# A change to a kernel

A Trainium2 kernel in raw Bass. Each change is traced through the code before it is run; then its result is given, and at the end why.

## The inputs

The reference program's inputs, by name, type and shape:

~~~text
x: float32 [64, 128, 128]
adj: float32 [64, 128, 128]
L0_gnn_w_se: float32 [3, 128]
L0_gnn_b_se: float32 [3]
L0_gnn_conv1_w: float32 [128, 128, 1]
L0_gnn_bn1_g: float32 [128]
L0_gnn_bn1_b: float32 [128]
L0_gnn_bn1_m: float32 [128]
L0_gnn_bn1_v: float32 [128]
L0_gnn_conv2_w: float32 [128, 128, 17]
L0_gnn_bn2_g: float32 [128]
L0_gnn_bn2_b: float32 [128]
L0_gnn_bn2_m: float32 [128]
L0_gnn_bn2_v: float32 [128]
L0_gnn_w_msg: float32 [128, 128]
L0_gnn_b_msg: float32 [128]
L0_gnn_w_ih: float32 [384, 256]
L0_gnn_b_ih: float32 [384]
L0_gnn_w_hh: float32 [384, 128]
L0_gnn_b_hh: float32 [384]
L0_ffn_gamma: float32 [128]
L0_ffn_beta: float32 [128]
L0_ffn_Wr: float32 [128, 8]
L0_ffn_br: float32 [8]
L0_ffn_W1: float32 [8, 128, 256]
L0_ffn_b1: float32 [8, 256]
L0_ffn_W2: float32 [8, 256, 128]
L0_ffn_b2: float32 [8, 128]
L1_gnn_W_q: float32 [128, 128]
L1_gnn_W_k: float32 [128, 128]
L1_gnn_W_v: float32 [128, 128]
L1_gnn_W_e: float32 [8, 1]
L1_gnn_W_o: float32 [128, 128]
L1_ffn_ln1_w: float32 [128]
L1_ffn_ln2_w: float32 [128]
L1_ffn_wq: float32 [128, 128]
L1_ffn_wk: float32 [64, 128]
L1_ffn_wv: float32 [64, 128]
L1_ffn_wo: float32 [128, 128]
L1_ffn_router_w: float32 [8, 128]
L1_ffn_w1: float32 [8, 341, 128]
L1_ffn_w2: float32 [8, 128, 341]
L1_ffn_w3: float32 [8, 341, 128]
~~~

## The kernel

This version passes the check below. Parts that the changes do not touch are left out, as marked.

~~~python
from contextlib import ExitStack
import numpy as np
import concourse.bass as bass
from concourse import mybir
F32 = mybir.dt.float32
F32R = mybir.dt.float32r
BF16 = mybir.dt.bfloat16
ALU = mybir.AluOpType
ACT = mybir.ActivationFunctionType
AX = mybir.AxisListType
B, N, D = 64, 128, 128
GB = 4
NG = B // GB
W = GB * N
# ... lines 15 to 22 left out
COLS = ["bn1_g", "bn1_b", "bn1_m", "bn1_v", "bn2_g", "bn2_b", "bn2_m", "bn2_v",
        "bi_r", "bi_z", "bi_n", "bh_r", "bh_z", "bh_n", "gamma", "beta", "ln1", "ln2"]
COL = {n: i for i, n in enumerate(COLS)}
NCOL = len(COLS) + 2 * E
# ... lines 27 to 33 stand in the diff
    step(NG - 1, 1)
def rise(g, k, per):
    return g * per + (k + 1)
def reached(g, k, per):
# ... lines 38 to 49 stand in the diff
    return t.matmul(out, w_lo, x_hi, start=False, stop=stop)
def f(ap):
    return ap.bitcast(F32)
def four(ap):
    return ap.rearrange("p (b n) -> p b n", b=GB)
def along(ap, shape):
    return ap.unsqueeze(ap.ndim).to_broadcast(shape)
def layer_norm_stats(v, sg, x_sb, g, stats, mv):
    for b in range(GB):
        i = v.bn_stats(stats[:, b, 0:6], x_sb[:, bass.ds(GB * g + b, 1), :].rearrange("p a d -> p (a d)"))
    i.then_inc(sg["stats"], 1)
    m0, q0, m1, q1, msum, mdif, qsum = (stats[:, :, k] for k in (1, 2, 4, 5, 6, 7, 8))
    v.wait_ge(sg["stats"], g + 1)
# ... lines 63 to 67 left out
    v.tensor_scalar(mv[:, 0, :], msum, 0.5, None, ALU.mult).then_inc(sg["squared"], 1)
    v.wait_ge(sg["squared"], g + 1)
    v.scalar_tensor_tensor(mv[:, 1, :], qsum, 1.0 / D, mdif, ALU.mult, ALU.add).then_inc(sg["mean_var"], 1)
# ... lines 71 to 75 left out
def layer0_gnn(nc, io, x_sb, c):
    with ExitStack() as ctx:
        def sb(name, shape, dt=F32):
            return ctx.enter_context(nc.sbuf_tensor("g0_" + name, shape, dt))
        bank = [ctx.enter_context(nc.psum_tensor(f"g0_bank{i}", [128, W], F32)) for i in range(8)]
        p_back, p_conv, p_s, p_adjT, p_msg, p_r, p_z, p_hn = bank
        p_front, p_dist = p_s, p_s
# ... lines 83 to 95 left out
        stats, mv = sb("stats", [128, GB, 9]), sb("mv", [128, 2, GB])
        rstd = sb("rstd", [128, GB])
        xn = sb("xn", [128, GB, D])
        xc = sb("xc", [128, 2, W])
        xcb = sb("xcb", [128, 2, W])
        xc_hi, xc_lo = sb("xc_hi", [128, W], F32R), sb("xc_lo", [128, W], F32R)
# ... lines 102 to 104 left out
        s3, s3sq = sb("s3", [3, W]), sb("s3sq", [3, W])
        ex, am = sb("ex", [128, W]), sb("am", [128, W])
        msg_pre, msg = sb("msg_pre", [128, W]), sb("msg", [128, W])
        cv = sb("cv", [128, W])
        cv_hi, cv_lo = sb("cv_hi", [128, W], F32R), sb("cv_lo", [128, W], F32R)
        nmp_hi, nmp_lo = sb("nmp_hi", [128, W], F32R), sb("nmp_lo", [128, W], F32R)
        tr, tz = sb("tr", [128, W]), sb("tz", [128, W])
        hn, pre_n, nn = sb("hn", [128, W]), sb("pre_n", [128, W]), sb("nn", [128, W])
        dx, upd = sb("dx", [128, W]), sb("upd", [128, W])
# ... lines 114 to 120 stand in the diff
        def _(q):
            q.dma_start(small_raw[:, :], io["small0"]).then_inc(sg["weights"], 16)
            q.dma_start(w_msg[:, :], io["w_msg"]).then_inc(sg["weights"], 16)
            q.dma_start(b_msg[:, :], io["b_msg"]).then_inc(sg["weights"], 16)
# ... lines 125 to 138 left out
        def _(t):
            def transpose_in(g):
                t.wait_ge(sg["xn"], g + 1)
                if has(g - 1):
                    t.wait_ge(sg["ex"], g)
                for b in range(GB):
                    i = t.transpose(p_front[:, bass.ts(b, N)], xn[:, b, :], c["ident"][:, :])
                i.then_inc(sg["xT"], 1)
# ... lines 147 to 155 left out
            def step(g, par):
                t.wait_ge(sg["xc_hi"], g + 1)
                t.wait_ge(sg["xc_lo"], g + 1)
                if has(g - 1):
                    t.wait_ge(sg["cv"], g)
                mm3(t, p_conv[:, :], *w(0), xc_hi[:, :], xc_lo[:, :]).then_inc(sg["conv1"], 1)
                t.matmul(p_s[0:3, :], w_se[:, :], xc[:, par, :], start=True, stop=True).then_inc(sg["s_out"], 1)
# ... lines 163 to 181 left out
                mm3(t, p_hn[:, :], *w(9), xc_hi[:, :], xc_lo[:, :]).then_inc(sg["gates_x"], 1)
# ... lines 183 to 222 left out
        def _(a):
            def evacuate_in(g, par):
                a.wait_ge(sg["xT"], g + 1)
                if has(g - 2):
                    a.wait_ge(sg["zx"], g - 1)
                if has(g - 2):
                    a.wait_ge(sg["dx"], g - 1)
                a.activation(xc[:, par, :], p_front[:, :], ACT.Copy).then_inc(sg["xc"], 1)
                if has(g - 1):
                    a.wait_ge(sg["gates_x"], g)
                a.activation(xc_hi[:, :], p_front[:, :], ACT.Copy).then_inc(sg["xc_hi"], 1)
# ... lines 234 to 279 left out
        def _(v):
            def split_in(g, par):
                v.wait_ge(sg["xc"], g + 1)
                v.wait_ge(sg["xc_hi"], g + 1)
                if has(g - 1):
                    v.wait_ge(sg["gates_x"], g)
                v.tensor_tensor(xc_lo[:, :], xc[:, par, :], f(xc_hi[:, :]), ALU.subtract).then_inc(sg["xc_lo"], 1)
# ... lines 287 to 289 left out
            def front_norm(g):
                v.wait_ge(sg["mean_var"], g + 1)
                v.wait_ge(sg["rstd"], g + 1)
                if has(g - 1):
                    v.wait_ge(sg["xT"], g)
                normalise(v, x_sb, g, mv, rstd, xn).then_inc(sg["xn"], 1)
# ... lines 296 to 312 left out
            def add_back(g):
                v.wait_ge(sg["upT"], g + 1)
                xg = x_sb[:, bass.ds(GB * g, GB), :]
                v.tensor_tensor(xg, xg, four(p_back[:, :]), ALU.add).then_inc(sg["added"], 1)
# ... lines 317 to 356 left out
            v.tensor_tensor(bn1_scale, c["col"]("bn1_g"), tmp[:, 0:1], ALU.mult).then_inc(sg["prep_vec"], 1)
            v.tensor_tensor(bn2_scale, c["col"]("bn2_g"), tmp[:, 1:2], ALU.mult).then_inc(sg["prep_vec"], 1)
            v.wait_ge(sg["prep_vec"], 3)
            v.tensor_tensor(bn1_shift, c["col"]("bn1_m"), bn1_scale, ALU.mult)
            v.tensor_tensor(bn2_shift, c["col"]("bn2_m"), bn2_scale, ALU.mult).then_inc(sg["prep_vec"], 1)
            v.wait_ge(sg["prep_vec"], 4)
            v.tensor_tensor(bn1_shift, c["col"]("bn1_b"), bn1_shift, ALU.subtract)
            v.tensor_tensor(bn2_shift, c["col"]("bn2_b"), bn2_shift, ALU.subtract).then_inc(sg["prep_vec"], 1)
            v.tensor_tensor(half_br, c["col"]("bi_r"), c["col"]("bh_r"), ALU.add)
            v.tensor_tensor(half_bz, c["col"]("bi_z"), c["col"]("bh_z"), ALU.add).then_inc(sg["prep_vec"], 1)
            v.tensor_scalar(half_bhn, c["col"]("bh_n"), 0.5, None, ALU.mult).then_inc(sg["prep_vec"], 1)
# ... lines 368 to 383 left out
        def _(p):
            def front(g):
                p.wait_ge(sg["mean_var"], g + 1)
                p.tensor_tensor(rstd[:, :], mv[:, 1, :], c["ln_eps"][:, 0:GB], ALU.add).then_inc(sg["var_eps"], 1)
                p.wait_ge(sg["var_eps"], g + 1)
                p.tensor_tensor(rstd[:, :], rstd[:, :], c["minus_half"][:, 0:GB], ALU.pow).then_inc(sg["rstd"], 1)
            def shifted(g, par):
                p.wait_ge(sg["xc"], g + 1)
                if has(g - 2):
                    p.wait_ge(sg["cv"], g - 1)
                p.tensor_tensor(xcb[:, par, :], xc[:, par, :], bn2_shift.to_broadcast([128, W]), ALU.add).then_inc(sg["xcb"], 1)
            def gru_diff(g, par):
# ... lines 396 to 398 left out
                p.tensor_tensor(dx[:, :], xc[:, par, :], nn[:, :], ALU.subtract).then_inc(sg["dx"], 1)
# ... lines 400 to 405 left out
            p.tensor_scalar(tmp[:, 0:1], c["col"]("bn1_v"), LN_EPS, None, ALU.add)
            p.tensor_scalar(tmp[:, 1:2], c["col"]("bn2_v"), LN_EPS, None, ALU.add).then_inc(sg["prep_pool"], 1)
# ... lines 408 to 414 left out
def ranks(v, sem, g, base, per, logits, gt, eq, rank, tri):
# ... lines 416 to 418 left out
    v.tensor_tensor(eq, other, mine, ALU.is_equal).then_inc(sem, 1)
    v.wait_ge(sem, rise(g, base, per))
    v.tensor_tensor(eq, eq, tri, ALU.mult).then_inc(sem, 1)
    v.wait_ge(sem, rise(g, base + 1, per))
    v.tensor_tensor(gt, gt, eq, ALU.add).then_inc(sem, 1)
    v.wait_ge(sem, rise(g, base + 2, per))
    v.tensor_reduce(rank, gt, AX.X, ALU.add).then_inc(sem, 1)
def layer0_ffn(nc, io, x_sb, c):
    with ExitStack() as ctx:
        def sb(name, shape, dt=F32):
            return ctx.enter_context(nc.sbuf_tensor("f0_" + name, shape, dt))
        bank = [ctx.enter_context(nc.psum_tensor(f"f0_bank{i}", [128, W], F32)) for i in range(8)]
        p_h, p_wb, p_y, p_front, p_back = bank[0:2], bank[2:4], bank[4:6], bank[6], bank[7]
# ... lines 432 to 441 left out
        stats, mv, rstd = sb("stats", [128, GB, 9]), sb("mv", [128, 2, GB]), sb("rstd", [128, 4, GB])
        xn = sb("xn", [128, GB, D])
        xc = sb("xc", [128, W])
        xc_hi, xc_lo = sb("xc_hi", [128, 2, W], F32R), sb("xc_lo", [128, 2, W], F32R)
# ... lines 446 to 451 left out
        wT = sb("wT", [2 * E, 2, W], F32R)
        h, hw = sb("h", [128, 2, W]), sb("hw", [128, 4, W])
        h_hi, h_lo = sb("h_hi", [128, RING, W], F32R), sb("h_lo", [128, RING, W], F32R)
# ... lines 455 to 461 stand in the diff
        @block.sync
        def _(q):
            for dst, src in ((w1_raw, io["w1_0"]), (w2_raw, io["w2_0"]), (b2_raw, io["b2_0"]), (pick_raw, io["pick_0"]),
                             (w_route, io["w_route0"]), (b_route, io["b_route0"]), (tri, io["tri"])):
                q.dma_start(dst[:, :], src).then_inc(sg["weights"], 16)
            q.wait_ge(sg["weights"], 16 * 7)
        @block.tensor
        def _(t):
            def transpose_in(g):
                t.wait_ge(sg["xn"], g + 1)
                if has(g - 1):
                    t.wait_ge(sg["wT"], g)
                for b in range(GB):
                    i = t.transpose(p_front[:, bass.ts(b, N)], xn[:, b, :], c["ident"][:, :])
                i.then_inc(sg["xT"], 1)
            def route(g):
                t.wait_ge(sg["xc"], g + 1)
                t.wait_ge(sg["xc_hi"], g + 1)
# ... lines 480 to 507 left out
            def step(g, par):
                for k in range(C):
                    if k == 0:
                        t.wait_ge(sg["xc_hi"], g + 1)
                        t.wait_ge(sg["xc_lo"], g + 1)
# ... lines 513 to 515 left out
                    mm3(t, p_h[k % 2][:, :], w1_hi[:, bass.ts(k, 128)], w1_lo[:, bass.ts(k, 128)],
                        xc_hi[:, par, :], xc_lo[:, par, :]).then_inc(sg["h_out"], 1)
# ... lines 518 to 545 left out
        def _(a):
            def evacuate_in(g, par):
                a.wait_ge(sg["xT"], g + 1)
                if has(g - 1):
                    a.wait_ge(sg["logits_out"], g)
                a.activation(xc[:, :], p_front[:, :], ACT.Identity, bias=c["col"]("beta"), scale=c["col"]("gamma")).then_inc(sg["xc"], 1)
                if reached(g, -C - 1, C):
                    a.wait_ge(sg["h_out"], rise(g, -C - 1, C))
                a.activation(xc_hi[:, par, :], p_front[:, :], ACT.Identity, bias=c["col"]("beta"),
                             scale=c["col"]("gamma")).then_inc(sg["xc_hi"], 1)
# ... lines 556 to 600 left out
        def _(v):
            def front_norm(g):
                v.wait_ge(sg["rstd_step"], rise(g, RSTD - 1, RSTD))
                if has(g - 1):
                    v.wait_ge(sg["xT"], g)
                normalise(v, x_sb, g, mv, rstd[:, 3, :], xn).then_inc(sg["xn"], 1)
            def split_in(g, par):
                v.wait_ge(sg["xc"], g + 1)
                v.wait_ge(sg["xc_hi"], g + 1)
                v.tensor_tensor(xc_lo[:, par, :], xc[:, :], f(xc_hi[:, par, :]), ALU.subtract).then_inc(sg["xc_lo"], 1)
# ... lines 611 to 641 left out
            def add_back(g):
                v.wait_ge(sg["yT"], g + 1)
                xg = x_sb[:, bass.ds(GB * g, GB), :]
                v.tensor_tensor(xg, xg, four(p_back[:, :]), ALU.add).then_inc(sg["added"], 1)
# ... lines 646 to 671 left out
            v.tensor_copy(b2_hi[:, :], b2_raw[:, :]).then_inc(sg["hi"], 1)
            v.wait_ge(sg["hi"], 1)
            v.tensor_tensor(w1_lo[:, :], w1_raw[:, :], f(w1_hi[:, :]), ALU.subtract).then_inc(sg["split"], 1)
            v.tensor_tensor(w2_lo[:, :], w2_raw[:, :], f(w2_hi[:, :]), ALU.subtract).then_inc(sg["split"], 1)
            v.tensor_tensor(b2_lo[:, :], b2_raw[:, :], f(b2_hi[:, :]), ALU.subtract).then_inc(sg["split"], 1)
# ... lines 677 to 685 left out
        def _(p):
            def front(g):
                double_norm_scale(p, sg, g, mv, rstd, c, RSTD, c["ln_eps"])
            def remainder(g, k):
# ... lines 690 to 692 left out
                p.tensor_tensor(h_lo[:, k % RING, :], hw[:, k % 4, :], f(h_hi[:, k % RING, :]),
                                ALU.subtract).then_inc(sg["h_lo"], 1)
# ... lines 695 to 701 left out
def double_norm_scale(p, sg, g, mv, rstd, c, per, eps2):
# ... lines 703 to 706 left out
    tt(rstd[:, 0, :], mv[:, 1, :], c["ln_eps"][:, 0:GB], ALU.add).then_inc(step, 1)
# ... lines 708 to 712 left out
    tt(rstd[:, 1, :], rstd[:, 1, :], mv[:, 1, :], ALU.mult).then_inc(step, 1)
# ... lines 714 to 719 left out
def attention(nc, io, x_sb, x2_sb, c):
    rope = x2_sb is not None
    pre = "a1_" if rope else "a0_"
    H = 4 if rope else 8
    HD = D // H
    HALVES = H // 4
    U = GB * HALVES
    T_LAG, PV_LAG = (1, 2) if rope else (2, 3)
    with ExitStack() as ctx:
        def sb(name, shape, dt=F32):
            return ctx.enter_context(nc.sbuf_tensor(pre + name, shape, dt))
        bank = [ctx.enter_context(nc.psum_tensor(f"{pre}bank{i}", [128, W], F32)) for i in range(8)]
        p_s, p_t, p_o, p_front, p_x = bank[0:2], bank[2:4], bank[4:6], bank[6], bank[7]
        NPROJ = 4 if rope else 2
        VH = 2 if rope else 8
        proj_raw = sb("proj_raw", [128, NPROJ * D])
        proj_hi, proj_lo = sb("proj_hi", [128, NPROJ * D], F32R), sb("proj_lo", [128, NPROJ * D], F32R)
        w_v, w_o = sb("w_v", [128, VH * HD]), sb("w_o", [128, D])
# ... lines 738 to 749 stand in the diff
        inv = sb("inv", [128, 2, 2 * H])
        yn, yT = sb("yn", [128, GB, D]), sb("yT", [128, W])
        if rope:
            cos, sin = sb("cos", [128, N]), sb("sin", [128, N])
            causal_raw, causal = sb("causal_raw", [128, N]), sb("causal", [128, N], BF16)
            rot_a, rot_b, rot = sb("rot_a", [128, 2, W]), sb("rot_b", [128, 2, W]), sb("rot", [128, 2, W])
        else:
            w_edge = sb("w_edge", [128, H])
            adj = sb("adj", [128, 2, GB, N])
            masked = sb("masked", [128, 2, GB, N], BF16)
            edge, scores = sb("edge", [128, 2, W]), sb("scores", [128, 2, W])
# ... lines 761 to 767 stand in the diff
        loads += [(cos, io["cos"]), (sin, io["sin"]), (causal_raw, io["causal"])] if rope else [(w_edge, io["w_edge"])]
# ... lines 769 to 779 stand in the diff
            if rope and reached(g, u, U):
# ... lines 781 to 787 stand in the diff
                s.dma_start(dst[:, :], src).then_inc(sg["weights"], 16)
            def load(g, par):
                if not rope:
# ... lines 791 to 796 left out
            def blocks(g, par):
                s.wait_ge(sg["k_hi"], g + 1)
                s.wait_ge(sg["k_lo"], g + 1)
                if reached(g, -U - 1, U):
# ... lines 801 to 810 stand in the diff
                        s.wait_ge(sg["input"], rise(g, 15, 16))
                    load(g + 1, 1 - par)
                    blocks(g + 1, 1 - par)
            s.wait_ge(sg["zeroed"], 2)
# ... lines 815 to 817 left out
        @block.tensor
        def _(t):
            def transpose_in(g):
                t.wait_ge(sg["xn"], g + 1)
                if has(g - 1):
                    t.wait_ge(sg["v"], g)
# ... lines 824 to 830 stand in the diff
                elif not rope:
                    t.wait_ge(sg["q_lo"], g + 1)
                elif n == 1:
# ... lines 834 to 837 left out
                elif n == 2:
                    t.wait_ge(sg["proj_a"], rise(g, 0, 2))
                else:
# ... lines 841 to 855 stand in the diff
                b, half = divmod(u, HALVES)
                out = p_s[u % 2][:, :]
                if u == 0:
                    t.wait_ge(sg["q_hi"], g + 1)
                    t.wait_ge(sg["q_lo"], g + 1)
                    t.wait_ge(sg["kb"], rise(g, KB - 1, KB))
                    if not rope:
                        t.wait_ge(sg["masked"], g + 1)
                if reached(g, u - 2, U):
                    t.wait_ge(sg["exp"] if rope else sg["scores"], rise(g, u - 2, U))
# ... lines 866 to 873 stand in the diff
                for h in range(4):
                    i = t.transpose(p_t[u % 2][:, bass.ts(h, N)], probs[:, u % 2, bass.ts(h, N)], c["ident"][:, :])
                i.then_inc(sg["pT_out"], 1)
# ... lines 877 to 889 left out
            def turn_y(g):
# ... lines 891 to 895 left out
                for b in range(GB):
                    i = t.transpose(p_x[:, bass.ts(b, N)], yn[:, b, :], c["ident"][:, :])
                i.then_inc(sg["yT_out"], 1)
            def out_product(g):
                t.wait_ge(sg["yT"], g + 1)
# ... lines 901 to 913 stand in the diff
                    if u >= T_LAG:
                        turn(g, u - T_LAG)
                    elif has(g - 1):
                        turn(g - 1, u - T_LAG + U)
                    if u >= PV_LAG:
                        weigh(g, par, u - PV_LAG)
                    elif has(g - 1):
                        weigh(g - 1, 1 - par, u - PV_LAG + U)
                    for side, n in PE_PLAN[u]:
# ... lines 923 to 933 stand in the diff
                    turn(NG - 1, U - T_LAG + j)
                weigh(NG - 1, 1, U - PV_LAG + j)
            turn_y(NG - 1)
# ... lines 937 to 950 stand in the diff
                if rope:
                    a.wait_ge(sg["rot"], rise(g, 0, 2))
                    a.activation(q_hi[:, par, :], rot[:, 0, :], ACT.Copy).then_inc(sg["q_hi"], 1)
                else:
                    a.wait_ge(sg["proj"], rise(g, 0, 2))
                    a.activation(q_hi[:, par, :], p_front[:, :], ACT.Copy, scale=SCALE).then_inc(sg["q_hi"], 1)
            def k_head(g):
                if has(g - 1):
# ... lines 959 to 968 stand in the diff
                    a.wait_ge(sg["pv"], rise(g, -U - 1, U))
                a.activation(v_ones[:, par, :, :, 0:HD],
                             p_front[:, 0:GB * VH * HD].rearrange("p (b h d) -> p b h d", b=GB, h=VH),
                             ACT.Copy).then_inc(sg["v"], 1)
            def exponent(g, u):
# ... lines 974 to 976 left out
                src = p_s[u % 2][:, :] if rope else scores[:, u % 2, :]
# ... lines 978 to 981 left out
            def evacuate_turned(g, u):
# ... lines 983 to 985 left out
                a.activation(probsT[:, u % 2, :], p_t[u % 2][:, :], ACT.Copy).then_inc(sg["pT_a"], 1)
            def y_in(g):
# ... lines 988 to 990 left out
                a.activation(yT[:, :], p_x[:, :], ACT.Copy).then_inc(sg["yT"], 1)
            def step(g, par):
                for u in range(U):
                    exponent(g, u)
                    if on_act(u - T_LAG):
                        if u >= T_LAG:
# ... lines 997 to 1017 stand in the diff
                    evacuate_turned(NG - 1, u)
            y_in(NG - 1)
        @block.vector
        def _(v):
            def front_norm(g):
                v.wait_ge(sg["rstd_step"], rise(g, RSTD - 1, RSTD))
                if has(g - 1):
                    v.wait_ge(sg["xT"], g)
                if rope:
                    normalise(v, x_sb, g, mv, rstd[:, 0, :], x2_sb[:, bass.ds(GB * g, GB), :]).then_inc(sg["base"], 1)
                normalise(v, x_sb, g, mv, rstd[:, 3 if rope else 0, :], xn).then_inc(sg["xn"], 1)
            def front_q(g, par):
                if rope:
                    rotate(g, 0)
                else:
                    v.wait_ge(sg["q_hi"], g + 1)
                    v.scalar_tensor_tensor(q_lo[:, par, :], p_front[:, :], SCALE, f(q_hi[:, par, :]), ALU.mult,
                                           ALU.subtract).then_inc(sg["q_lo"], 1)
            def front_k(g):
                if rope:
# ... lines 1038 to 1044 stand in the diff
                    v.wait_ge(sg["rot"], rise(g - 1, 1, 2))
                scale = 1.0 if n else SCALE
                v.scalar_tensor_tensor(four(rot_a[:, n, :]), four(p_front[:, :]), scale,
                                       cos[:, :].unsqueeze(1).to_broadcast([128, GB, N]), ALU.mult, ALU.mult).then_inc(sg["proj_a"], 1)
                v.wait_ge(sg["proj"], rise(g, 2 * n + 1, 4))
                v.scalar_tensor_tensor(four(rot_b[:, n, :]), four(p_x[:, :]), scale,
                                       sin[:, :].unsqueeze(1).to_broadcast([128, GB, N]), ALU.mult, ALU.mult).then_inc(sg["proj_b"], 1)
            def mask(g, par):
                v.wait_ge(sg["input"], rise(g, 15, 16))
                if reached(g, -U - 1, U):
                    v.wait_ge(sg["s_out"], rise(g, -U - 1, U))
                v.tensor_scalar(masked[:, par, :, :], adj[:, par, :, :], 0.0, NEG, ALU.is_equal,
                                ALU.mult).then_inc(sg["masked"], 1)
            def unit(g, u):
                v.wait_ge(sg["s_out"], rise(g, u, U))
                if reached(g, u - 2, U):
                    v.wait_ge(sg["exp"], rise(g, u - 2, U))
                src = p_s[u % 2]
                if not rope:
# ... lines 1064 to 1066 left out
                    src = scores[:, u % 2, :]
                v.tensor_reduce(top[:, u % 2, :], four(src[:, :]), AX.X, ALU.max, negate=True).then_inc(sg["top"], 1)
# ... lines 1069 to 1073 left out
            def divide(g):
# ... lines 1075 to 1086 left out
            def add_back(g):
                v.wait_ge(sg["o_out"], g + 1)
                xg = (x2_sb if rope else x_sb)[:, bass.ds(GB * g, GB), :]
                if rope:
                    v.wait_ge(sg["base"], g + 1)
                v.tensor_tensor(xg, xg, four(p_x[:, :]), ALU.add).then_inc(sg["added"], 1)
            def step(g, par):
                for u in range(U):
                    unit(g, u)
                    if not on_act(u - T_LAG):
                        if u >= T_LAG:
# ... lines 1098 to 1125 stand in the diff
            v.tensor_copy(ident_bf[:, :], c["ident"][:, :])
            v.tensor_copy(proj_hi[:, :], proj_raw[:, :]).then_inc(sg["hi"], 1)
            v.wait_ge(sg["hi"], 1)
            v.tensor_tensor(proj_lo[:, :], proj_raw[:, :], f(proj_hi[:, :]), ALU.subtract).then_inc(sg["split"], 1)
            layer_norm_stats(v, sg, x_sb, 0, stats, mv)
            front_norm(0)
            if not rope:
# ... lines 1133 to 1138 stand in the diff
                    evacuate_turned(NG - 1, u)
            divide(NG - 1)
            add_back(NG - 1)
        @block.gpsimd
        def _(p):
            def scales(g):
                if rope:
                    double_norm_scale(p, sg, g, mv, rstd, c, RSTD, c["rms_eps"])
                else:
                    p.wait_ge(sg["mean_var"], g + 1)
# ... lines 1149 to 1158 stand in the diff
                    p.wait_ge(sg["input"], rise(g, 15, 16))
                if reached(g, u - 2, U):
                    p.wait_ge(sg["scores"], rise(g, u - 2, U))
                p.tensor_tensor(four(edge[:, u % 2, :]), adj[:, par, b, :].unsqueeze(1).to_broadcast([128, 4, N]),
                                w_edge[:, 4 * half:4 * half + 4].unsqueeze(2).to_broadcast([128, 4, N]),
                                ALU.mult).then_inc(sg["edge"], 1)
            def rotated(g, par, n):
                p.wait_ge(sg["proj_b"], rise(g, n, 2))
                if has(g - 1):
                    p.wait_ge(sg["k_lo"] if n else sg["q_lo"], g)
                if n:
                    if has(g - 1):
                        p.wait_ge(sg["k_hi"], g)
                else:
# ... lines 1173 to 1179 stand in the diff
            def step(g, par):
# ... lines 1181 to 1201 stand in the diff
def layer1_attention(nc, io, x_sb, x2_sb, c):
    attention(nc, io, x_sb, x2_sb, c)
def layer1_ffn(nc, io, x_sb, x2_sb, c):
    with ExitStack() as ctx:
        def sb(name, shape, dt=F32):
            return ctx.enter_context(nc.sbuf_tensor("f1_" + name, shape, dt))
        bank = [ctx.enter_context(nc.psum_tensor(f"f1_bank{i}", [128, W], F32)) for i in range(8)]
        p_gate, p_up, p_wb, p_y, p_front = bank[0:2], bank[2:4], bank[4:6], bank[6], bank[7]
# ... lines 1210 to 1218 left out
        stats, mv, rstd = sb("stats", [128, GB, 9]), sb("mv", [128, 2, GB]), sb("rstd", [128, GB])
        xn, xc = sb("xn", [128, GB, D]), sb("xc", [128, W])
        xc_hi, xc_lo = sb("xc_hi", [128, 2, W], F32R), sb("xc_lo", [128, 2, W], F32R)
# ... lines 1222 to 1230 left out
        sg = {n: ctx.enter_context(nc.semaphore("f1_" + n)) for n in """small raw0 raw1 hi split stats pairs squared mean_var rstd_step xn xT xc xc_hi
            xc_lo logits_out logits route shifted ex w_head w_cat wT_out wT gate up wb act gated h h_hi h_lo y_out y yT
            result stored residual""".split()}
        block = ctx.enter_context(nc.Block())
        ROUTE = 11
        @block.sync
        def _(q):
            q.dma_start(w_route[:, :], io["w_route1"]).then_inc(sg["small"], 16)
            q.dma_start(tri[:, :], io["tri"]).then_inc(sg["small"], 16)
            for n in range(8):
                src = (io["w1_1"], io["w3_1"], io["w2_1"], io["pick_1"])[n // 2]
                if n >= 2:
                    q.wait_ge(sg["split"], n - 1)
                q.dma_start(raw[0:src.shape[0], n % 2, :], src[:, bass.ts(n % 2, HALF)]).then_inc(
                    (sg["raw0"], sg["raw1"])[n % 2], 16)
            def step(g, par):
# ... lines 1247 to 1249 left out
                q.dma_start(io["out"][bass.ds(GB * g, GB), :, :].rearrange("b n d -> n b d"),
                            four(result[:, par, :])).then_inc(sg["stored"], 16)
            over_groups(q, step)
            q.wait_ge(sg["stored"], 16 * NG)
        @block.tensor
        def _(t):
            def transpose_in(g):
                t.wait_ge(sg["xn"], g + 1)
                if has(g - 1):
                    t.wait_ge(sg["wT"], g)
                if has(g - 2):
                    t.wait_ge(sg["result"], g - 1)
                for b in range(GB):
                    i = t.transpose(p_front[:, bass.ts(b, N)], xn[:, b, :], c["ident"][:, :])
                i.then_inc(sg["xT"], 1)
            def route(g):
                t.wait_ge(sg["xc"], g + 1)
                t.wait_ge(sg["xc_hi"], g + 1)
# ... lines 1268 to 1333 left out
        def _(a):
            def evacuate_in(g, par):
                a.wait_ge(sg["xT"], g + 1)
                if has(g - 1):
                    a.wait_ge(sg["logits_out"], g)
                a.activation(xc[:, :], p_front[:, :], ACT.Copy, scale=c["col"]("ln2")).then_inc(sg["xc"], 1)
                if reached(g, -NT - 1, NT):
                    a.wait_ge(sg["up"], rise(g, -NT - 1, NT))
                a.activation(xc_hi[:, par, :], p_front[:, :], ACT.Copy, scale=c["col"]("ln2")).then_inc(sg["xc_hi"], 1)
# ... lines 1343 to 1388 left out
        def _(v):
            def front_norm(g):
                v.wait_ge(sg["rstd_step"], rise(g, 3, 4))
                if has(g - 1):
                    v.wait_ge(sg["xT"], g)
                for b in range(GB):
                    i = v.tensor_scalar(xn[:, b, :], x2_sb[:, bass.ds(GB * g + b, 1), :].rearrange("p a d -> p (a d)"),
                                        rstd[:, b:b + 1], None, ALU.mult)
                i.then_inc(sg["xn"], 1)
# ... lines 1398 to 1401 left out
            def split_in(g, par):
                v.wait_ge(sg["xc"], g + 1)
                v.wait_ge(sg["xc_hi"], g + 1)
                v.tensor_tensor(xc_lo[:, par, :], xc[:, :], f(xc_hi[:, par, :]), ALU.subtract).then_inc(sg["xc_lo"], 1)
# ... lines 1406 to 1469 left out
            for n in range(6):
                hi, lo = ((w1_hi, w1_lo), (w3_hi, w3_lo), (w2_hi, w2_lo))[n // 2]
                cols = bass.ts(n % 2, HALF)
                v.wait_ge((sg["raw0"], sg["raw1"])[n % 2], 16 * (n // 2 + 1))
                v.tensor_copy(hi[:, cols], raw[:, n % 2, :]).then_inc(sg["hi"], 1)
# ... lines 1475 to 1490 left out
        def _(p):
            def scales(g):
                p.wait_ge(sg["mean_var"], g + 1)
                p.tensor_tensor(rstd[:, :], mv[:, 0, :], mv[:, 0, :], ALU.mult).then_inc(sg["rstd_step"], 1)
                p.wait_ge(sg["rstd_step"], rise(g, 0, 4))
                p.tensor_tensor(rstd[:, :], rstd[:, :], mv[:, 1, :], ALU.add).then_inc(sg["rstd_step"], 1)
                p.wait_ge(sg["rstd_step"], rise(g, 1, 4))
                p.tensor_tensor(rstd[:, :], rstd[:, :], c["rms_eps"][:, 0:GB], ALU.add).then_inc(sg["rstd_step"], 1)
                p.wait_ge(sg["rstd_step"], rise(g, 2, 4))
                p.tensor_tensor(rstd[:, :], rstd[:, :], c["minus_half"][:, 0:GB], ALU.pow).then_inc(sg["rstd_step"], 1)
# ... lines 1501 to 1511 left out
def constants(nc, ctx, io):
    def sb(name, shape, dt=F32):
        return ctx.enter_context(nc.sbuf_tensor(name, shape, dt))
# ... lines 1515 to 1517 left out
    with nc.Block() as block:
        @block.sync
        def _(q):
            q.dma_start(ident[:, :], io["ident"]).then_inc(loaded, 16)
            q.dma_start(cols[:, :], io["cols"]).then_inc(loaded, 16)
            q.wait_ge(loaded, 32)
        @block.gpsimd
        def _(p):
            p.memset(minus_half[:, :], -0.5)
            p.memset(ln_eps[:, :], LN_EPS)
            p.memset(rms_eps[:, :], RMS_EPS)
    def col(name):
# ... lines 1530 to 1532 left out
def program(nc, io):
    with ExitStack() as ctx:
        x_sb = ctx.enter_context(nc.sbuf_tensor("x_sb", [128, B, D], F32))
# ... lines 1536 to 1542 left out
def laid_out(a):
    A = {k: np.asarray(v) for k, v in a.items()}
    rows = lambda m: np.ascontiguousarray(m)
# ... lines 1546 to 1567 left out
def more(A, rows):
# ... lines 1569 to 1584 left out
    return {
# ... lines 1586 to 1592 left out
        "cos": rows(np.tile(np.cos(angle), (4, 1))), "sin": rows(np.tile(np.sin(angle) * sign, (4, 1))),
# ... lines 1594 to 1599 left out
def kernel(**inputs):
# ... lines 1601 to 1607 left out
    io["out"] = nc.dram_tensor("out", (B, N, D), F32, kind="ExternalOutput").ap()
# ... lines 1609 to 1611 left out
~~~

## The check

Each version is built for the chip and then run in the instruction-level simulator with its race detector on. The run must end, and the outputs must be finite and agree with the reference within bounds. A version can fail by a data race, a semaphore race, a deadlock, NaN or inf, wrong values, a read of memory that it has not written, or a refusal by the build. The simulator fills memory that was never written with NaN and refuses most reads of bytes that still belong to an earlier tile.

## Change 1, to the kernel above

~~~diff
--- before.py
+++ after.py
@@ -27,7 +27,7 @@
 def over_groups(eng, step):
     step(0, 0)
     step(1, 1)
-    with eng.Fori(2, NG - 2, 2) as g:
+    with eng.Fori(2, NG - 3, 2) as g:
         step(g, 0)
         step(g + 1, 1)
     step(NG - 2, 0)
@@ -38,12 +38,15 @@
     return not isinstance(g, int) or g * per + k >= 0
 def has(g):
     return not isinstance(g, int) or 0 <= g < NG
-def clear(nc, sg):
-    with nc.Block() as block:
-        @block.gpsimd
-        def _(p):
-            for sem in sg.values():
-                p.sem_clear(sem)
+def clear_behind(nc, sg):
+    def leave(failed, *_):
+        if not failed:
+            with nc.Block() as block:
+                @block.gpsimd
+                def _(p):
+                    for sem in sg.values():
+                        p.sem_clear(sem)
+    return leave
 def mm3(t, out, w_hi, w_lo, x_hi, x_lo, start=True, stop=True):
     t.matmul(out, w_hi, x_hi, start=start, stop=False)
     t.matmul(out, w_hi, x_lo, start=False, stop=False)
@@ -114,7 +117,7 @@
         sg = {n: ctx.enter_context(nc.semaphore("g0_" + n)) for n in """weights input prep_pool prep_vec split stats pairs squared mean_var var_eps rstd xn
             xT xc xc_hi xc_lo xcb conv1 h1 h1_hi h1_lo s_out s3 s3sq msg_out msg_pre msg adjT am gates_x dist ex
             conv2 cv cv_hi cv_lo nmp nmp_hi nmp_lo gates tr tz hn rn pre_n nn dx zx upd upT added""".split()}
-        ctx.callback(clear, nc, sg)
+        ctx.push(clear_behind(nc, sg))
         block = ctx.enter_context(nc.Block())
         n_weights = 6
         @block.sync
@@ -455,7 +458,7 @@
         y = sb("y", [128, W])
         sg = {n: ctx.enter_context(nc.semaphore("f0_" + n)) for n in """weights hi split stats pairs squared mean_var rstd_step xn xT xc xc_hi xc_lo
             logits_out logits route gap tanh_gap w_cat wT_out wT wb h_out h hw h_hi h_lo y_out y yT added""".split()}
-        ctx.callback(clear, nc, sg)
+        ctx.push(clear_behind(nc, sg))
         block = ctx.enter_context(nc.Block())
         RSTD = 7
         ROUTE = 10
@@ -738,12 +741,12 @@
         ident_bf = sb("ident_bf", [128, 128], BF16)
         stats, mv, rstd = sb("stats", [128, GB, 9]), sb("mv", [128, 2, GB]), sb("rstd", [128, 4, GB])
         xn = sb("xn", [128, GB, D])
-        xc = sb("xc", [128, W])
-        xc_hi, xc_lo = sb("xc_hi", [128, W], F32R), sb("xc_lo", [128, W], F32R)
+        xc = sb("xc", [128, 2, W])
+        xc_hi, xc_lo = sb("xc_hi", [128, 2, W], F32R), sb("xc_lo", [128, 2, W], F32R)
         q_hi, q_lo = sb("q_hi", [128, 2, W], F32R), sb("q_lo", [128, 2, W], F32R)
-        k_hi, k_lo = sb("k_hi", [128, W], F32R), sb("k_lo", [128, W], F32R)
-        kb_hi = sb("kb_hi", [128, 2, H, GB, N], F32R)
-        kb_lo = sb("kb_lo", [128, 2, H, GB, N], F32R)
+        k_split = sb("k_split", [128, 2, W], F32R)
+        k_hi, k_lo = k_split[:, 0, :], k_split[:, 1, :]
+        k_blocks = sb("k_blocks", [128, 2, 2, H, GB, N], F32R)
         v_ones = sb("v_ones", [128, 2, GB, VH, HD + 1])
         top = sb("top", [128, 2, 4])
         probs, probsT = sb("probs", [128, 2, W]), sb("probsT", [128, 2, W])
@@ -761,7 +764,7 @@
         sg = {n: ctx.enter_context(nc.semaphore(pre + n)) for n in """weights zeroed hi split input stats pairs squared mean_var rstd_step xn xT xc
             xc_hi xc_lo proj proj_a proj_b rot q_hi q_lo k_hi k_lo kb v_out v masked edge s_out scores top exp
             pT_out pT_v pT_a pv inv yn yT_out yT o_out added base""".split()}
-        ctx.callback(clear, nc, sg)
+        ctx.push(clear_behind(nc, sg))
         block = ctx.enter_context(nc.Block())
         loads = [(proj_raw, io["proj1"] if rope else io["proj0"]), (w_v, io["w_v1"] if rope else io["w_v0"]),
                  (w_o, io["w_o1"] if rope else io["w_o0"])]
@@ -769,11 +772,12 @@
         RSTD = 7 if rope else 2
         SCALE = float(np.float32(1.0 / np.sqrt(np.float32(HD))))
         if rope:
-            PE_PLAN = [[("front", 0)], [("front", 1), ("front", 2)], [("front", 3), ("front", 4), ("back", 0)],
-                       [("back", 1), ("front", 5)]]
+            PE_PLAN = [[("front", 0), ("front", 1)], [("front", 2), ("front", 3)], [("front", 4), ("back", 0)],
+                       [("in", 0), ("back", 1)]]
+            NORM, SPLIT, Q_AT, K_AT, V_AT, IN_AT, Y_AT, ADD_AT = 2, 3, 0, 1, 2, 3, 2, 3
         else:
-            PE_PLAN = [[], [("front", 0)], [], [("front", 1), ("back", 0)], [("back", 1), ("front", 2)], [],
-                       [("front", 3)], []]
+            PE_PLAN = [[("front", 0)], [("front", 1)], [], [("front", 2)], [("back", 0)], [("in", 0), ("back", 1)], [], []]
+            NORM, SPLIT, Q_AT, K_AT, V_AT, IN_AT, Y_AT, ADD_AT = 4, 6, 1, 2, 4, 6, 5, 6
         def on_act(u):
             return not rope and u % 2 == 1
         def turned(eng, g, u):
@@ -781,7 +785,7 @@
                 eng.wait_ge(sg["pT_v"], rise(g, u, U))
             if not rope and reached(g, u // 2, U // 2):
                 eng.wait_ge(sg["pT_a"] if on_act(u) else sg["pT_v"], rise(g, u // 2, U // 2))
-        KB = 32 * H
+        KB = 16 * H
         @block.sync
         def _(s):
             for dst, src in loads:
@@ -801,10 +805,10 @@
                     s.wait_ge(sg["s_out"], rise(g, -U - 1, U))
                 if has(g - 1):
                     s.wait_ge(sg["kb"], rise(g - 1, KB - 1, KB))
-                for src, dst in ((k_hi, kb_hi), (k_lo, kb_lo)):
-                    for h in range(H):
-                        rows = slice(HD * h, HD * h + HD)
-                        s.dma_start(f(dst[rows, par, h, :, :]), four(f(src[rows, :]))).then_inc(sg["kb"], 16)
+                for h in range(H):
+                    rows = slice(HD * h, HD * h + HD)
+                    s.dma_start(f(k_blocks[rows, par, :, h, :, :]),
+                                f(k_split[rows, :, :]).rearrange("p s (b n) -> p s b n", b=GB)).then_inc(sg["kb"], 16)
             def step(g, par):
                 if has(g + 1):
                     if not rope:
@@ -824,7 +828,7 @@
                 for b in range(GB):
                     i = t.transpose(p_front[:, bass.ts(b, N)], xn[:, b, :], c["ident"][:, :])
                 i.then_inc(sg["xT"], 1)
-            def project(g, n):
+            def project(g, par, n):
                 if n == 0:
                     t.wait_ge(sg["xc_hi"], g + 1)
                     t.wait_ge(sg["xc_lo"], g + 1)
@@ -841,15 +845,15 @@
                     t.wait_ge(sg["proj_b"], rise(g, 0, 2))
                 out = p_x if rope and n % 2 else p_front
                 mm3(t, out[:, :], proj_hi[:, bass.ts(n, D)], proj_lo[:, bass.ts(n, D)],
-                    xc_hi[:, :], xc_lo[:, :]).then_inc(sg["proj"], 1)
-            def values(g):
+                    xc_hi[:, par, :], xc_lo[:, par, :]).then_inc(sg["proj"], 1)
+            def values(g, par):
                 if rope:
                     t.wait_ge(sg["proj_a"], rise(g, 1, 2))
                 else:
                     t.wait_ge(sg["k_lo"], g + 1)
                 width = VH * HD
                 for b in range(GB):
-                    i = t.matmul(p_front[:, b * width:(b + 1) * width], xc[:, bass.ts(b, N)], w_v[:, :],
+                    i = t.matmul(p_front[:, b * width:(b + 1) * width], xc[:, par, bass.ts(b, N)], w_v[:, :],
                                  start=True, stop=True)
                 i.then_inc(sg["v_out"], 1)
             def score(g, par, u):
@@ -866,8 +870,8 @@
                 mask = causal[:, :] if rope else masked[:, par, b, :]
                 t.matmul(four(out), ident_bf[:, :], mask.unsqueeze(1).to_broadcast([128, 4, N]), start=True, stop=False)
                 heads, nodes = slice(4 * half, 4 * half + 4), bass.ts(b, N)
-                mm3(t, four(out), q_hi[:, par, nodes], q_lo[:, par, nodes], kb_hi[:, par, heads, b, :],
-                    kb_lo[:, par, heads, b, :], start=False).then_inc(sg["s_out"], 1)
+                mm3(t, four(out), q_hi[:, par, nodes], q_lo[:, par, nodes], k_blocks[:, par, 0, heads, b, :],
+                    k_blocks[:, par, 1, heads, b, :], start=False).then_inc(sg["s_out"], 1)
             def turn(g, u):
                 t.wait_ge(sg["exp"], rise(g, u, U))
                 turned(t, g, u - 2)
@@ -901,13 +905,11 @@
                 for b in range(GB):
                     i = t.matmul(p_x[:, bass.ts(b, N)], yT[:, bass.ts(b, N)], w_o[:, :], start=True, stop=True)
                 i.then_inc(sg["o_out"], 1)
-            def front(g, n):
-                if n == 0:
-                    transpose_in(g)
-                elif n <= NPROJ:
-                    project(g, n - 1)
+            def front(g, par, n):
+                if n < NPROJ:
+                    project(g, par, n)
                 else:
-                    values(g)
+                    values(g, par)
             def step(g, par):
                 for u in range(U):
                     score(g, par, u)
@@ -923,11 +925,15 @@
                         if side == "back" and has(g - 1):
                             (turn_y, out_product)[n](g - 1)
                         if side == "front" and has(g + 1):
-                            front(g + 1, n)
+                            front(g + 1, 1 - par, n)
+                        if side == "in" and has(g + 2):
+                            transpose_in(g + 2)
             t.wait_ge(sg["weights"], 16 * len(loads))
             t.wait_ge(sg["split"], 1)
-            for n in range(NPROJ + 2):
-                front(0, n)
+            transpose_in(0)
+            for n in range(NPROJ + 1):
+                front(0, 0, n)
+            transpose_in(1)
             over_groups(t, step)
             for j in range(PV_LAG):
                 if j < T_LAG:
@@ -937,14 +943,14 @@
             out_product(NG - 1)
         @block.scalar
         def _(a):
-            def evacuate_in(g):
+            def evacuate_in(g, par):
                 a.wait_ge(sg["xT"], g + 1)
                 if rope:
-                    a.activation(xc[:, :], p_front[:, :], ACT.Copy, scale=c["col"]("ln1")).then_inc(sg["xc"], 1)
-                    a.activation(xc_hi[:, :], p_front[:, :], ACT.Copy, scale=c["col"]("ln1")).then_inc(sg["xc_hi"], 1)
+                    a.activation(xc[:, par, :], p_front[:, :], ACT.Copy, scale=c["col"]("ln1")).then_inc(sg["xc"], 1)
+                    a.activation(xc_hi[:, par, :], p_front[:, :], ACT.Copy, scale=c["col"]("ln1")).then_inc(sg["xc_hi"], 1)
                 else:
-                    a.activation(xc[:, :], p_front[:, :], ACT.Copy).then_inc(sg["xc"], 1)
-                    a.activation(xc_hi[:, :], p_front[:, :], ACT.Copy).then_inc(sg["xc_hi"], 1)
+                    a.activation(xc[:, par, :], p_front[:, :], ACT.Copy).then_inc(sg["xc"], 1)
+                    a.activation(xc_hi[:, par, :], p_front[:, :], ACT.Copy).then_inc(sg["xc_hi"], 1)
             def q_head(g, par):
                 if reached(g, -U - 1, U):
                     a.wait_ge(sg["s_out"], rise(g, -U - 1, U))
@@ -959,10 +965,10 @@
                     a.wait_ge(sg["kb"], rise(g - 1, KB - 1, KB))
                 if rope:
                     a.wait_ge(sg["rot"], rise(g, 1, 2))
-                    a.activation(k_hi[:, :], rot[:, 1, :], ACT.Copy).then_inc(sg["k_hi"], 1)
+                    a.activation(k_hi, rot[:, 1, :], ACT.Copy).then_inc(sg["k_hi"], 1)
                 else:
                     a.wait_ge(sg["proj"], rise(g, 1, 2))
-                    a.activation(k_hi[:, :], p_front[:, :], ACT.Copy).then_inc(sg["k_hi"], 1)
+                    a.activation(k_hi, p_front[:, :], ACT.Copy).then_inc(sg["k_hi"], 1)
             def values(g, par):
                 a.wait_ge(sg["v_out"], g + 1)
                 if reached(g, -U - 1, U):
@@ -997,21 +1003,22 @@
                             evacuate_turned(g, u - T_LAG)
                         elif has(g - 1):
                             evacuate_turned(g - 1, u - T_LAG + U)
-                    if has(g - 1) and u == (2 if rope else 3):
+                    if has(g + 1):
+                        if u == Q_AT + rope:
+                            q_head(g + 1, 1 - par)
+                        if u == K_AT + rope:
+                            k_head(g + 1)
+                        if u == V_AT:
+                            values(g + 1, 1 - par)
+                    if has(g + 2) and u == IN_AT:
+                        evacuate_in(g + 2, par)
+                    if has(g - 1) and u == Y_AT:
                         y_in(g - 1)
-                    if has(g + 1):
-                        if u == (0 if rope else 1):
-                            evacuate_in(g + 1)
-                        if u == (2 if rope else 3):
-                            q_head(g + 1, 1 - par)
-                        if u == (3 if rope else 4):
-                            k_head(g + 1)
-                        if u == (3 if rope else 6):
-                            values(g + 1, 1 - par)
-            evacuate_in(0)
+            evacuate_in(0, 0)
             q_head(0, 0)
             k_head(0)
             values(0, 0)
+            evacuate_in(1, 1)
             over_groups(a, step)
             for u in range(U - T_LAG, U):
                 if on_act(u):
@@ -1038,7 +1045,7 @@
                     rotate(g, 1)
                 else:
                     v.wait_ge(sg["k_hi"], g + 1)
-                    v.tensor_tensor(k_lo[:, :], p_front[:, :], f(k_hi[:, :]), ALU.subtract).then_inc(sg["k_lo"], 1)
+                    v.tensor_tensor(k_lo, p_front[:, :], f(k_hi), ALU.subtract).then_inc(sg["k_lo"], 1)
             def rotate(g, n):
                 v.wait_ge(sg["proj"], rise(g, 2 * n, 4))
                 if has(g - 1):
@@ -1098,28 +1105,24 @@
                             evacuate_turned(g, u - T_LAG)
                         elif has(g - 1):
                             evacuate_turned(g - 1, u - T_LAG + U)
-                    if has(g + 1) and u == 0:
-                        layer_norm_stats(v, sg, x_sb, g + 1, stats, mv)
-                        front_norm(g + 1)
-                    if has(g + 1) and not rope:
-                        if u == 2:
+                    if has(g + 1):
+                        if u == Q_AT:
+                            front_q(g + 1, 1 - par)
+                        if u == K_AT:
+                            front_k(g + 1)
+                        if u == 3 and not rope:
                             mask(g + 1, 1 - par)
-                        if u == 3:
-                            front_q(g + 1, 1 - par)
-                        if u == 4:
-                            front_k(g + 1)
-                    if has(g + 1) and rope:
-                        if u == 1:
-                            front_q(g + 1, 1 - par)
-                        if u == 2:
-                            front_k(g + 1)
-                    if has(g - 1):
-                        if u == PV_LAG - 1:
-                            divide(g - 1)
-                        if u == (3 if rope else 5):
-                            add_back(g - 1)
+                    if has(g - 1) and u == PV_LAG - 1:
+                        divide(g - 1)
+                    if has(g + 2):
+                        if u == 0:
+                            layer_norm_stats(v, sg, x_sb, g + 2, stats, mv)
+                        if u == NORM:
+                            front_norm(g + 2)
+                    if has(g - 1) and u == ADD_AT:
+                        add_back(g - 1)
             v.memset(v_ones[:, :, :, :, HD:HD + 1], 1.0)
-            v.memset(f(kb_hi[:, :, :, :, :]), 0.0).then_inc(sg["zeroed"], 1)
+            v.memset(f(k_blocks[:, 0, :, :, :, :]), 0.0).then_inc(sg["zeroed"], 1)
             v.wait_ge(sg["weights"], 16 * len(loads))
             if rope:
                 v.tensor_copy(causal[:, :], causal_raw[:, :])
@@ -1133,6 +1136,8 @@
                 mask(0, 0)
             front_q(0, 0)
             front_k(0)
+            layer_norm_stats(v, sg, x_sb, 1, stats, mv)
+            front_norm(1)
             over_groups(v, step)
             for u in range(U - T_LAG, U):
                 if not on_act(u):
@@ -1149,10 +1154,10 @@
                     p.tensor_tensor(rstd[:, 0, :], mv[:, 1, :], c["ln_eps"][:, 0:GB], ALU.add).then_inc(sg["rstd_step"], 1)
                     p.wait_ge(sg["rstd_step"], rise(g, 0, RSTD))
                     p.tensor_tensor(rstd[:, 0, :], rstd[:, 0, :], c["minus_half"][:, 0:GB], ALU.pow).then_inc(sg["rstd_step"], 1)
-            def split_in(g):
+            def split_in(g, par):
                 p.wait_ge(sg["xc"], g + 1)
                 p.wait_ge(sg["xc_hi"], g + 1)
-                p.tensor_tensor(xc_lo[:, :], xc[:, :], f(xc_hi[:, :]), ALU.subtract).then_inc(sg["xc_lo"], 1)
+                p.tensor_tensor(xc_lo[:, par, :], xc[:, par, :], f(xc_hi[:, par, :]), ALU.subtract).then_inc(sg["xc_lo"], 1)
             def edge_bias(g, par, u):
                 b, half = divmod(u, HALVES)
                 if u == 0:
@@ -1173,7 +1178,7 @@
                     if has(g - 1):
                         p.wait_ge(sg["q_hi"], g)
                 p.tensor_tensor(rot[:, n, :], rot_a[:, n, :], rot_b[:, n, :], ALU.add).then_inc(sg["rot"], 1)
-                hi, lo, s_hi, s_lo = ((k_hi[:, :], k_lo[:, :], sg["k_hi"], sg["k_lo"]) if n else
+                hi, lo, s_hi, s_lo = ((k_hi, k_lo, sg["k_hi"], sg["k_lo"]) if n else
                                       (q_hi[:, par, :], q_lo[:, par, :], sg["q_hi"], sg["q_lo"]))
                 p.wait_ge(s_hi, g + 1)
                 p.tensor_tensor(lo, rot[:, n, :], f(hi), ALU.subtract).then_inc(s_lo, 1)
@@ -1181,21 +1186,23 @@
                 for u in range(U):
                     if not rope:
                         edge_bias(g, par, u)
-                    if has(g + 1):
+                    if rope and has(g + 1) and u in (Q_AT, K_AT):
+                        rotated(g + 1, 1 - par, int(u == K_AT))
+                    if has(g + 2):
                         if u == 0:
-                            scales(g + 1)
-                        if u == 1:
-                            split_in(g + 1)
-                        if rope and u >= 2:
-                            rotated(g + 1, 1 - par, u - 2)
-            p.memset(f(kb_lo[:, :, :, :, :]), 0.0).then_inc(sg["zeroed"], 1)
+                            scales(g + 2)
+                        if u == SPLIT:
+                            split_in(g + 2, par)
+            p.memset(f(k_blocks[:, 1, :, :, :, :]), 0.0).then_inc(sg["zeroed"], 1)
             if not rope:
                 p.wait_ge(sg["weights"], 16 * len(loads))
             scales(0)
-            split_in(0)
+            split_in(0, 0)
             if rope:
                 rotated(0, 0, 0)
                 rotated(0, 0, 1)
+            scales(1)
+            split_in(1, 1)
             over_groups(p, step)
 def layer1_gnn(nc, io, x_sb, c):
     attention(nc, io, x_sb, None, c)
~~~

### Trace

Step 1. Inventory, in diff order.
- `over_groups`: loop end changes from NG-2 = 14 to NG-3 = 13.
- `clear` becomes `clear_behind`, registered by `ctx.push` in g0, f0 and attention.
- Attention buffers: `xc`, `xc_hi`, `xc_lo` gain a parity slot; `k_hi`/`k_lo` become halves of `k_split`; `kb_hi`/`kb_lo` become `k_blocks[128, par, split, H, GB, N]`.
- New `PE_PLAN` and position constants; `KB` goes from 32*H to 16*H; one DMA per head.
- Tensor: `transpose_in` runs two groups ahead. Its bank is p_front.
- Scalar, vector and gpsimd: `evacuate_in`, stats, `front_norm`, `scales` and `split_in` move to g+2, and prologues gain group 1.
- Memsets split `k_blocks` by parity.

Step 2. Loop trips. NG = 16. Old g = 2,4,...,12; new end 13 still admits 12 and excludes 14. The tail runs 14 and 15. The largest new group index is (12+1)+2 = 15, so `bass.ds(GB * g + b, 1)` reaches 63 of 64. With g symbolic `has` is always true, and 15 is legal. Tail: `has(16)` is false at step 14. Groups 0 and 1 come from the prologue and 2 to 15 from steps 0 to 13: 16 in all.

Step 3. Clearing. `ExitStack.push` of a plain function calls it with three exception arguments; `leave(failed, *_)` takes them and returns None. It is registered before the Block, so it still runs after the Block closes and before the semaphores are released.

Step 4. Space, non-rope. `k_blocks` is 2*2*8*512*4 = 65536 B, the same as kb_hi plus kb_lo. `k_split` is 4096 B as before. The three xc buffers add 6144 B. Printed attention buffers come to about 125 KiB. With x_sb at 32 KiB, and x2_sb at 32 KiB if it is live, the sum is about 189 KiB, well below 208 KiB.

Step 5. Are all bytes of `k_blocks` zeroed? Vector clears `k_blocks[:, 0, ...]` (parity 0, both splits) and gpsimd clears `[:, 1, ...]` (parity 1). `s.wait_ge(sg["zeroed"], 2)` stands before the block copies. The off-head rows are therefore zeros for both parities.

Step 6. Block copies. Destination `k_blocks[rows, par, :, h, :, :]` is [HD, 2, 4, 128], and the source rearranged to `p s b n` is the same. Partitions stay in dim 0, and the split step stays inside a row. The DMA is F32 to F32 after the bitcast, so no cast. Eight DMAs of 16 give 128 = 16*8; rope has four, 64 = 16*4. `rise(g, KB-1, KB)` is the full total of groups 0..g, and `blocks` waits for the previous total first, so a partial count from two groups cannot meet a wait. The Trainium skill (DMA: Bandwidth & Descriptors) states that only the full increment means data landed; each use is a full total.

Step 7. Can k_split be overwritten under a copy? `k_head(g)` waits `kb` for g-1, and k_lo follows `k_hi`. `blocks` waits both `k_hi` and `k_lo` at g+1 before reading both halves. The score reads [128, 4, N] from split 0 and split 1, the right hi and lo for `mm3`.

Step 8. p_front, non-rope, middle step g. u=0 project 0 waits xc_hi and xc_lo at g+2; the subtract waits xc too, so both evacuations of the bank are done. u=1 project 1 waits q_lo. u=3 values waits k_lo. u=5 `transpose_in(g+2)` waits xn g+3 and `v` at g+2, the evacuation of values(g+1). In the prologue, `transpose_in(1)` waits v >= 1. The bank has one owner throughout.

Step 9. xc[par] reused by g+2 while group g is read? Evacuation waits xT >= g+3; that transpose follows v >= g+2, hence the completion of values(g+1), and matmuls complete in order, so project(g) and values(g) are finished. `split_in(g)` finished before project(g,0). `split_in(g+2)` waits xc and xc_hi at g+3 before writing xc_lo[par]. This covers all three buffers.

Step 10. xn, mv and rstd have one slot for a lead of two. `front_norm(g+2)` waits xT >= g+2, so xn of g+1 has been transposed. Vector alternates stats(n), front_norm(n), stats(n+1) in the prologue and in steps. `front_norm` waits the last rstd step, so gpsimd has finished with mv before the next stats. `scales(n+1)` waits mean_var, which vector increments only after normalise(n) on its FIFO.

Step 11. Cycle search, non-rope, step g. Scalar u=1 q_head needs project 0 at PE u=0; vector u=1 front_q needs q_hi; PE u=1 project 1 needs q_lo; scalar and vector u=2 give k_hi and k_lo; PE u=3 values; scalar u=4 evacuates. Vector u=4 normalises using scales issued at gpsimd u=0. PE u=4 turn_y needs yn from vector u=2. PE u=5 transposes, then out_product needs yT from scalar u=5, which needs exponent(5), whose score precedes both. Scalar u=6 evacuates, and gpsimd u=6 splits after edge_bias(6). Vector u=6 adds back. Each wait points backward in this order.

Step 12. Rope, U=4. PE u=0 projects 0 and 1; vector u=0 rotates; gpsimd u=0 `rotated` waits q_hi, made by scalar at u=1 after exponent(1). Does exponent(1) need gpsimd? Its source is p_s and vector unit(1), so no. gpsimd then runs scales(g+2), needed by vector at u=2. PE u=1 projects 2 and 3 after proj_a and proj_b; vector u=1 rotates K, then divides. Scalar u=2 makes k_hi, which gpsimd u=1 awaits, then evacuates values and takes y_in. PE u=3 transposes and multiplies; scalar, gpsimd and vector u=3 finish. No cycle appears.

Step 13. p_x in rope. The order project 1, project 3, turn_y, out_product is the old one. The deciding waits for project 1 and turn_y are partly left out, but the p_x sequence they guard is unchanged. rot_a is held by `rot` rise(g-1,1,2).

Step 14. v_ones and q slots of the other parity. The earlier values(g+1) at u=4 (rope 2) waits all pv of group g-1, whose last weigh is PE u=2 (rope 1). q_head waits all s_out of g-1. The mask, at u=3 now, keeps its input and s_out waits, and score(g+1,0) waits `masked`.

Step 15. Weighing. No fault was found. The riskiest new access is `evacuate_in(g + 2, par)` overwriting xc[par]; `a.wait_ge(sg["xT"], g + 1)`, backed by the `v` wait in `transpose_in`, closes it. The remaining doubt is the hidden lines and the loop's odd span. The forecast is a pass.

Verdict before the run: it passes the check (chance of passing: 85 in 100).

### Result

The version passed the check.

## Why change 1 passed

A near version deadlocked:

~~~text
DeadlockException: Deadlock detected!
simulate(): machine quiescent with 21 timeline(s) still parked — deadlock:
  Core 0: ACT waits for DVE, DVE waits for PE, PE waits for ACT.
  The program has branches, so an instruction said to be still to come may never run.
  Core 0: ACT is stuck at I-8998 (EventSemaphore, just before kernel.py:985): a1_top (Sem151) is 3 and must be >= 4. DVE I-9366 (TensorReduce, kernel.py:1075) would add 1, but comes 1 instruction after I-9365, where DVE is stuck; 20 more instructions would add to it.
  Core 0: DVE is stuck at I-9365 (EventSemaphore, just before kernel.py:
~~~

From that version to this one:

~~~diff
--- before.py
+++ after.py
@@ -773,7 +773,7 @@
         SCALE = float(np.float32(1.0 / np.sqrt(np.float32(HD))))
         if rope:
-            PE_PLAN = [[("front", 0), ("front", 1)], [("front", 2), ("front", 3)], [("front", 4), ("in", 0), ("back", 0)],
-                       [("back", 1)]]
-            NORM, SPLIT, Q_AT, K_AT, V_AT, IN_AT, Y_AT, ADD_AT = 2, 3, 0, 1, 3, 3, 2, 3
+            PE_PLAN = [[("front", 0), ("front", 1)], [("front", 2), ("front", 3)], [("front", 4), ("back", 0)],
+                       [("in", 0), ("back", 1)]]
+            NORM, SPLIT, Q_AT, K_AT, V_AT, IN_AT, Y_AT, ADD_AT = 2, 3, 0, 1, 2, 3, 2, 3
         else:
             PE_PLAN = [[("front", 0)], [("front", 1)], [], [("front", 2)], [("back", 0)], [("in", 0), ("back", 1)], [], []]
~~~

The easiest place to break is the rope plan, where PE transposes group g+2 into `p_front`. `transpose_in` waits on `sg["v"]`, which for group g+2 must reach g+2: ACT's `values(g + 1, 1 - par)` must already have emptied the bank.

In the near version, PE met ("in", 0) at u=2, but `V_AT` was 3. In its order, ACT reaches `values` only after `exponent(g, 3)`, which needs the fourth `top`. DVE makes that in `unit(g, 3)` after `v.wait_ge(sg["s_out"], rise(g, u, U))`, and `score(g, par, 3)` comes on PE after the blocked transpose. The message fits the first step: `a1_top` is 3 and must be at least 4, DVE is one instruction before its TensorReduce, and the chain is ACT, DVE, PE, ACT. The semaphores on which DVE and PE wait are not printed; likely `s_out` and `v`.

This version puts `("in", 0)` at u=3, after `score(g, par, 3)`, and sets `V_AT` to 2, so ACT empties the bank after `exponent(g, 2)`. By the printed order either edit alone seems to break this cycle; neither alone was run. The rule comes from the code: each engine meets its waits in the order in which its block issues them. The pass says nothing about timing on a chip.

The trace in hindsight. Step 12 decided it: it walked the rope order and found no cycle. It was thin at the critical point. It says "PE u=3 transposes and multiplies" without naming the `v` wait or matching it to `values` on ACT at u=2. Step 8 named that wait, but only for the non-rope order, and step 15 chose the reuse of `xc[par]` as the riskiest access instead of this cycle.

Step 13 rested partly on left-out waits around `p_x`. The result settles for the simulator that doubt and the one over the loop end of 13, which still admits g = 12.

To carry over. When a software pipeline is run one group further ahead, find for each early wait on a PSUM bank's release the slot where the other engine issues that release, and check that nothing before it on that engine needs work queued behind the wait; do this for each variant of the plan.
